# A change to a kernel

A Trainium2 kernel in raw Bass. Each change is traced through the code before it is run; then its result is given, and at the end why.

## The inputs

From the reference program:

~~~python
kernel_name = 'mk_xattn_ffn_d4_seqx_r8_385ab8'
~~~

The reference program's inputs, by name, type and shape:

~~~text
x: float32 [4, 512, 128]
ctx_1024: float32 [4, 32, 128]
mask_BxSxS2_ik1: int32 [4, 512, 32]
mask_BxS2_bk0: bool [4, 32]
L0_xattn_Wq: float32 [128, 128]
L0_xattn_bq: float32 [128]
L0_xattn_Wk: float32 [128, 128]
L0_xattn_bk: float32 [128]
L0_xattn_Wv: float32 [128, 128]
L0_xattn_bv: float32 [128]
L0_xattn_Wo: float32 [128, 128]
L0_xattn_bo: float32 [128]
L0_ffn_w_router: float32 [8, 128]
L0_ffn_w_gate: float32 [256, 128]
L0_ffn_w_down: float32 [8, 128, 256]
L1_xattn_Wq: float32 [128, 128]
L1_xattn_bq: float32 [128]
L1_xattn_Wk: float32 [128, 128]
L1_xattn_bk: float32 [128]
L1_xattn_Wv: float32 [128, 128]
L1_xattn_bv: float32 [128]
L1_ffn_Wg: float32 [128, 8]
L1_ffn_Ws1: float32 [128, 256]
L1_ffn_Ws3: float32 [128, 256]
L1_ffn_Ws2: float32 [256, 128]
L1_ffn_We1: float32 [8, 128, 256]
L1_ffn_We3: float32 [8, 128, 256]
L1_ffn_We2: float32 [8, 256, 128]
L2_xattn_q_w: float32 [128, 128]
L2_xattn_q_b: float32 [128]
L2_xattn_kv_w: float32 [128, 256]
L2_xattn_kv_b: float32 [256]
L2_xattn_proj_w: float32 [128, 128]
L2_xattn_proj_b: float32 [128]
L2_ffn_ln1_g: float32 [128]
L2_ffn_ln1_b: float32 [128]
L2_ffn_w1: float32 [512, 128]
L2_ffn_b1: float32 [512]
L2_ffn_ln2_g: float32 [512]
L2_ffn_ln2_b: float32 [512]
L2_ffn_w2: float32 [128, 512]
L2_ffn_b2: float32 [128]
L3_xattn_w_q: float32 [128, 128]
L3_xattn_b_q: float32 [128]
L3_xattn_w_k: float32 [128, 128]
L3_xattn_b_k: float32 [128]
L3_xattn_w_v: float32 [128, 128]
L3_xattn_b_v: float32 [128]
L3_xattn_w_o: float32 [128, 128]
L3_xattn_b_o: float32 [128]
L3_ffn_Wg: float32 [128, 12]
L3_ffn_Wup: float32 [12, 128, 512]
L3_ffn_bup: float32 [12, 512]
L3_ffn_Wdown: float32 [12, 512, 128]
L3_ffn_bdown: float32 [12, 128]
~~~

## The kernel

This version passes the check below. Parts that the changes do not touch are left out, as marked.

~~~python
import concourse.bass as bass
import numpy as np
from concourse import mybir
from contextlib import ExitStack
F32 = mybir.dt.float32
F16 = mybir.dt.float16
BF16 = mybir.dt.bfloat16
I32 = mybir.dt.int32
U32 = mybir.dt.uint32
U8 = mybir.dt.uint8
ALU = mybir.AluOpType
ACT = mybir.ActivationFunctionType
AX = mybir.AxisListType.X
P = 128
BATCHES, SEQ, KEYS = 4, 512, 32
TILES = SEQ // P
NTILES = BATCHES * TILES
HEADS, DEPTH = 16, 8
QUADS = 4
VCOLS = 36
# ... lines 21 to 26 stand in the diff
MAGIC = float(0x5F3759DF)
W_GATE = 0
W_DOWN0 = W_GATE + 256
W_1 = W_DOWN0 + 2 * E0 * P
W_3 = W_1 + S1 * 256
W_2 = W_3 + S1 * 256
W_UP = W_2 + S1 * 256
# ... lines 34 to 54 left out
class Chain:
    def __init__(self, eng, sem, per, rnd):
        self.eng, self.sem, self.per, self.rnd, self.at = eng, sem, per, rnd, 0
    def then(self, ins, between=None):
        self.at += 1
        ins.then_inc(self.sem, 1)
        if between:
            between()
        self.eng.wait_ge(self.sem, self.rnd * self.per + self.at)
    def done(self):
        assert self.at == self.per, (self.at, self.per)
# ... lines 66 to 69 left out
def build(nc, x, ctx, attw, cols, rows, biases, router, moe_w, mlp_w, bdown, mask1, mask2, consts, out):
    stack = ExitStack()
    with stack:
# ... lines 73 to 78 left out
        X = sb("X", [P, NTILES, P])
# ... lines 80 to 114 left out
        big = sb("big", [P, 2, 4, SEQ])
        sub = [big[:, 0, j, :].rearrange("p (h k) -> p h k", k=KEYS) for j in range(2)]
        prob = [big[:, 0, 2 + j, :] for j in range(2)]
        probT = [big[:, 1, j, :].rearrange("p (c t) -> p c t", t=P) for j in range(2)]
        hh = sb("hh", [P, 2, 4, SEQ], F16)
        hl = sb("hl", [P, 2, 4, SEQ], F16)
# ... lines 121 to 137 left out
        gsum = sb("gsum", [P, TILES])
        gden = sb("gden", [P, TILES])
        gmax = sb("gmax", [P, TILES])
        mask16 = sb("mask16", [P, TILES, E0], F16)
        before = sb("before", [P, TILES + 1, E0], F16)
        cw = sb("cw", [P, TILES, 12])
        acc = o
        bias32 = big[0:1, 1, 2:4, :].rearrange("p a b -> p (a b)")
        inv1 = mx[:, 0, 0:TILES]
        allow, penal, s1a, s1b = (big[:, 1, 2, i * P:(i + 1) * P].rearrange("p (t k) -> p t k", k=KEYS)
# ... lines 148 to 151 left out
        pb = [stack.enter_context(nc.psum_tensor(f"pb{i}", [P, 512], F32)) for i in range(8)]
        hl_f = [hl[:, j, 0:2, :].bitcast(F32).rearrange("p a b -> p (a b)").rearrange("p (c t) -> p c t", t=P)
# ... lines 154 to 158 left out
        shared = ("ln", "xn", "xT_mm", "xT", "q_mm", "q", "scores", "subbed", "exped", "pT_mm", "pT", "av",
# ... lines 160 to 164 left out
        common = ("ln", "xn", "xT_mm", "xT", "xh", "xl", "route_mm", "diff", "gexp", "dve", "cw", "up", "act", "hh",
                  "split", "down", "acc", "x")
        own = {0: ("masks", "count_mm"), 1: ("prod",), 3: ("cwT_mm", "cwT", "bias_mm", "bias")}
        F = {l: sems(f"f{l}", *common, *own[l]) for l in (0, 1, 3)}
        M = sems("m", "ln", "xn", "ln2", "xn2", "xT_mm", "xT", "up", "gelu", "dve", "n", "nT_mm", "nT", "down", "x")
        block = stack.enter_context(nc.Block())
        XADD = {"a0": (A[0]["x"], 1, 0), "f0": (F[0]["x"], 1, 0), "a1": (A[1]["x"], 1, 0), "f1": (F[1]["x"], 1, 0),
                "a2": (A[2]["x"], 1, ROUND0[2]), "f2": (M["x"], 1, 0), "a3": (A[3]["x"], 1, ROUND0[3]),
                "f3": (F[3]["x"], 1, 0)}
        SET = {"a0": (A[0], 0), "f0": (F[0], 0), "a1": (A[1], 0), "f1": (F[1], 0), "a2": (A[2], ROUND0[2]),
               "f2": (M, 0), "a3": (A[3], ROUND0[3]), "f3": (F[3], 0)}
        NEXT = {"a0": "f0", "f0": "a1", "a1": "f1", "f1": "a2", "a2": "f2", "f2": "a3", "a3": "f3", "f3": None}
        def following(stage, b, more):
            return (stage, b + 1) if more else (NEXT[stage], 0)
        ORDER = ["a0", "f0", "a1", "f1", "a2", "f2", "a3", "f3"]
        def stage_wait(eng, stage, b):
            n = ORDER.index(stage)
            if n == 0:
                eng.wait_ge(ld["x"], 16)
            else:
                s, k, done = XADD[ORDER[n - 1]]
                eng.wait_ge(s, (b + 1) * k + done)
# ... lines 187 to 192 stand in the diff
            sp.dma_start(col[:, :], cols).then_inc(ld["small"], 16)
            sp.dma_start(kc[:, :], consts).then_inc(ld["const"], 16)
            sp.dma_start(X[:, :, :], x.rearrange("(t p) d -> p t d", p=P)).then_inc(ld["x"], 16)
            sp.dma_start(aw[:, :, :], attw).then_inc(ld["att"], 16)
            sp.dma_start(row[:, :], rows.to_broadcast([P, R_COLS])).then_inc(ld["small"], 16)
# ... lines 198 to 214 left out
        def _(pool):
# ... lines 216 to 223 left out
            def keys_apart(l):
                pool.wait_ge(pre["kT"], 4)
                for b in range(BATCHES):
                    ins = nc.gpsimd.tensor_tensor(kbd[l][:, b, :, :], bcast(kT[:, l, b, :], 1, HEADS),
                                                  bcast(headm, 2, KEYS), ALU.mult)
# ... lines 229 to 231 left out
            def cut(n, at):
                dst = bass.ds((2 * at + n) * PIECE, PIECE)
                factor = scale64[:, :].to_broadcast([P, PIECE])
                pool.wait_ge(ld_w[n], 16 * (at + 1))
                nc.gpsimd.tensor_tensor(scaled[n][:, :], raw[n][:, :], factor, ALU.mult)
                nc.gpsimd.tensor_tensor(WH[:, dst], raw[n][:, :], factor, ALU.mult)
                pool.drain()
                nc.gpsimd.tensor_tensor(WL[:, dst], scaled[n][:, :], WH[:, dst], ALU.subtract)\
                    .then_inc(w["raw_used"], 1)
            with pool.Fori(0, PIECES // 2) as i:
                cut(0, i)
# ... lines 243 to 248 stand in the diff
            act.wait_ge(ld["small"], 80)
            for n, l in enumerate((0, 1, 2, 3)):
                act.wait_ge(pre["kT_mm"], n + 1)
                A_(kT[:, l, :, :], pb[n % 2][:, 0:P].rearrange("p (b k) -> p b k", k=KEYS), ACT.Identity,
                   bias=col[:, C_BK[l]:C_BK[l] + 1]).then_inc(pre["kT"], 1)
            def turned(stage, b):
                if stage in (None, "f2"):
                    return
                s, r0 = SET[stage]
                act.wait_ge(s["xT_mm"], (b + r0) + 1)
                A_(xnT[:, :], pb[6][:, :], ACT.Copy).then_inc(s["xT"], 1)
                if stage[0] == "f":
                    A_(xh[:, b, :], pb[6][:, :], ACT.Copy).then_inc(s["xh"], 1)
            def query(stage, b):
                if stage is not None and stage[0] == "a":
                    s, r0 = SET[stage]
                    l = int(stage[1])
                    act.wait_ge(s["q_mm"], (b + r0) + 1)
                    A_(qT[:, :], pb[6][:, :], ACT.Identity, bias=col[:, C_BQ[l]:C_BQ[l] + 1]).then_inc(s["q"], 1)
            def heads(l):
# ... lines 269 to 280 left out
                def body(b, left):
                    after = following(f"a{l}", b, left > 0)
                    copy(b, 0)
                    ex(b, 2)
                    copy(b, 1)
                    turned(*after)
                    ex(b, 3)
                    copy(b, 2)
                    query(*after)
                    copy(b, 3)
                    if left:
                        ex(b + 1, 0)
                    act.wait_ge(s["oT_mm"], (b + r0) + 1)
                    A_(oT[:, :], pb[7][:, :], ACT.Copy).then_inc(s["oT"], 1)
                    if left:
                        ex(b + 1, 1)
                    elif l != 2:
                        route_exp(l, 0)
                if l == 0:
                    turned("a0", 0)
                    query("a0", 0)
                ex(0, 0)
                ex(0, 1)
                with act.Fori(0, BATCHES - 2) as b:
                    body(b, 2)
                body(BATCHES - 2, 1)
# ... lines 307 to 324 stand in the diff
                    act.wait_ge(s["route_mm"], b + 1)
                    A_(gexp[:, :, 0:E1], pb[6][:, 0:TILES * E1].rearrange("p (t e) -> p t e", e=E1), ACT.Exp,
                       scale=-1.0).then_inc(s["gexp"], 1)
                else:
# ... lines 329 to 331 left out
            def moe0():
                s = F[0]
                def hidden(b, first=False):
                    for c in range(2):
                        act.wait_ge(s["up"], 2 * b + c + 1)
                        A_(big[:, 0, c, :], pb[c][:, :], ACT.Silu, scale=1.0 / WSCALE).then_inc(s["act"], 1)
                    act.wait_ge(s["act"], 2 * b + 2)
                    if not first:
                        act.wait_ge(s["down"], TILES * b)
                    A_(hh[:, 0, 0:2, :], big[:, 0, 0:2, :], ACT.Copy).then_inc(s["hh"], 1)
                def body(b, more):
                    turned(*following("f0", b, more))
                    query(*following("f0", b, more))
                    if more:
                        route_exp(0, b + 1)
                        hidden(b + 1)
                hidden(0, first=True)
                with act.Fori(0, BATCHES - 1) as b:
                    body(b, True)
                body(BATCHES - 1, False)
            def moe1():
                s = F[1]
                def hidden(b, e, j, at=0):
                    g = S1 * b + e
                    for c in range(2):
                        act.wait_ge(s["up"], 4 * g + 2 * c + 1)
                        A_(big[:, j, at + c, :], pb[c][:, :], ACT.Silu, scale=1.0 / WSCALE).then_inc(s["act"], 1)
                    for c in range(2):
                        act.wait_ge(s["prod"], 2 * g + c + 1)
                        A_(hh[:, j, at + c, :], big[:, j, at + c, :], ACT.Copy).then_inc(s["hh"], 1)
                def pair(b, p, at=0):
                    hidden(b, 2 * p + 1, 1)
                    hidden(b, 2 * p + 2, 0, at)
                def body(b, more):
                    with act.Fori(0, 2) as p:
                        pair(b, p)
                    turned(*following("f1", b, more))
                    pair(b, 2)
                    query(*following("f1", b, more))
                    if more:
                        route_exp(1, b + 1)
                    pair(b, 3, AT_LAST)
                    if more:
                        hidden(b + 1, 0, 0)
                hidden(0, 0, 0)
                with act.Fori(0, BATCHES - 1) as b:
                    body(b, True)
                body(BATCHES - 1, False)
            def moe3():
                s = F[3]
                def hidden(b, e, j):
                    g = E3 * b + e
                    for c in range(4):
                        act.wait_ge(s["up"], 4 * g + c + 1)
                        A_(big[:, j, c, :], pb[c][:, :], ACT.Gelu, scale=1.0 / WSCALE,
                           bias=col[:, bass.ds(C_BUP + 4 * e + c, 1)]).then_inc(s["act"], 1)
                        if c >= 2:
                            act.wait_ge(s["act"], 4 * g + 2 * c - 2)
                            A_(hh[:, j, 2 * c - 4:2 * c - 2, :], big[:, j, 2 * c - 4:2 * c - 2, :], ACT.Copy)\
                                .then_inc(s["hh"], 1)
# ... lines 392 to 397 left out
                def body(b, more):
                    with act.Fori(0, 2) as p:
                        pair(b, p)
                    if more:
                        turned("f3", b + 1)
                    with act.Fori(2, 4) as p:
                        pair(b, p)
                    if more:
                        route_exp(3, b + 1)
                    pair(b, 4)
                    hidden(b, E3 - 1, 1)
                    if more:
                        copy_cwT(b + 1)
                        hidden(b + 1, 0, 0)
# ... lines 412 to 416 left out
            def mlp():
                s = M
                def prep(b):
                    act.wait_ge(s["xT_mm"], b + 1)
                    A_(xnT[:, :], pb[6][:, :], ACT.Identity, scale=col[:, C_G1:C_G1 + 1],
                       bias=col[:, C_B1:C_B1 + 1]).then_inc(s["xT"], 1)
                def gelu(b, t, first=False):
# ... lines 424 to 426 left out
                    A_(big[:, 1, t, :], pb[t][:, :], ACT.Gelu).then_inc(s["gelu"], 1)
                def affine(b, t):
                    act.wait_ge(s["nT_mm"], TILES * b + t + 1)
                    if t >= 2:
                        act.wait_ge(s["down"], TILES * b + t - 1)
# ... lines 432 to 435 left out
                def body(b, left):
                    if left == 0:
                        query("a3", 0)
                    if left:
                        for t in range(TILES):
                            gelu(b + 1, t)
                    for t in range(TILES):
                        affine(b, t)
                    if left > 1:
                        prep(b + 2)
                    elif left:
                        turned("a3", 0)
# ... lines 448 to 460 left out
        def _(pe):
            mm = nc.tensor.matmul
            def pairs(dst, stat, mov, start, stop):
                (sh, sl), (mh, ml) = stat, mov
                mm(dst, sh, mh, start=start, stop=False)
                mm(dst, sl, mh, start=False, stop=False)
                return mm(dst, sh, ml, start=False, stop=stop)
# ... lines 468 to 496 left out
            def first_product(stage, b):
# ... lines 498 to 505 left out
                n, at = ((E0, 0), (E1, E0), None, (E3, E0 + E1))[l]
# ... lines 507 to 511 left out
            def heads(l):
# ... lines 513 to 556 left out
                def body(b, left):
                    after = following(f"a{l}", b, left > 0)
                    turn(b, 0)
                    scores(b, 2)
                    turn(b, 1)
                    values(b, 0)
                    turn_normal(*after)
                    scores(b, 3)
                    turn(b, 2)
                    values(b, 1)
                    first_product(*after)
                    turn(b, 3)
                    values(b, 2)
                    if left:
                        scores_next(b + 1, 0)
                    values(b, 3)
                    if left:
                        scores_next(b + 1, 1)
                    turn_values(b)
                    pe.wait_ge(s["oT"], (b + r0) + 1)
                    project(b)
# ... lines 578 to 590 left out
            def single():
                s = A[1]
                def body(b, more):
                    pe.wait_ge(s["q"], b + 1)
                    for t in range(TILES):
                        ins = mm(pb[0][:, t * KEYS:(t + 1) * KEYS], qT[:, t * P:(t + 1) * P],
                                 kT[:, 1, b, :], start=True, stop=True)
                    ins.then_inc(s["scores"], 1)
                    turn_normal(*following("a1", b, more))
                    pe.wait_ge(s["exped"], b + 1)
                    for t in range(TILES):
                        ins = nc.tensor.transpose(pb[1][0:KEYS, t * P:(t + 1) * P], s1a[:, t, :], ident)
                    ins.then_inc(s["pT_mm"], 1)
                    first_product(*following("a1", b, more))
                    pe.wait_ge(s["pT"], b + 1)
                    for t in range(TILES):
                        ins = mm(pb[4][:, t * P:(t + 1) * P], p1T[:, t * P:(t + 1) * P], v1[:, b, :],
                                 start=True, stop=True)
                    ins.then_inc(s["av"], 1)
                with pe.Fori(0, BATCHES - 1) as b:
                    body(b, True)
                body(BATCHES - 1, False)
            def moe0():
# ... lines 614 to 623 left out
                def up(b):
                    pe.wait_ge(s["xl"], b + 1)
                    for c in range(2):
                        pairs(pb[c][:, :], gate_w[c], (xh[:, b, :], xl[:, b, :]), True, True).then_inc(s["up"], 1)
                def down(b, t):
                    if t == 0:
                        pe.wait_ge(s["split"], b + 1)
                    if t >= 2:
                        pe.wait_ge(s["acc"], E0 * (TILES * b + t - 1))
                    for n in range(2):
                        for c in range(2):
                            at = W_DOWN0 + c * E0 * P + n * 512
                            tok = slice(t * P, (t + 1) * P)
                            ins = pairs(pb[2 + 2 * (t % 2) + n][:, :], (hh[:, 0, c, tok], hl[:, 0, c, tok]),
                                        (WH[:, at:at + 512], WL[:, at:at + 512]), c == 0, c == 1)
                    ins.then_inc(s["down"], 1)
                def body(b, more):
                    down(b, 0)
                    down(b, 1)
                    turn_normal(*following("f0", b, more))
                    down(b, 2)
                    first_product(*following("f0", b, more))
                    if more:
                        up(b + 1)
                    down(b, 3)
                    if more:
                        count(b + 1)
# ... lines 651 to 655 left out
                with pe.Fori(0, BATCHES - 1) as b:
                    body(b, True)
                body(BATCHES - 1, False)
            def wpair(at, n=P):
                return WH[:, bass.ds(at, n)], WL[:, bass.ds(at, n)]
            def moe1():
                s = F[1]
                def up(b, e, guard=True):
                    g = S1 * b + e
                    for c in range(2):
                        for i, base in enumerate((W_1, W_3)):
                            if guard and i:
                                pe.wait_ge(s["prod"], 2 * g + c - 1)
                            elif guard:
# ... lines 670 to 681 stand in the diff
                    up(b, 2 * p + 1)
                    down(b, 2 * p, 0)
                    up(b, 2 * p + 2)
                    down(b, 2 * p + 1, 1)
                def body(b, more):
                    with pe.Fori(0, 2) as p:
                        pair(b, p)
                    turn_normal(*following("f1", b, more))
                    pair(b, 2)
                    first_product(*following("f1", b, more))
                    pair(b, 3)
# ... lines 693 to 699 stand in the diff
                with pe.Fori(0, BATCHES - 1) as b:
                    body(b, True)
                body(BATCHES - 1, False)
            def moe3():
                s = F[3]
                def up(b, e, guard=True):
                    g = E3 * b + e
                    for c in range(4):
                        if guard:
                            pe.wait_ge(s["act"], 4 * g - 3 + c)
                        pairs(pb[c][:, :], wpair(W_UP + e * 512 + c * P),
                              (xh[:, b, :], xl[:, b, :]), True, True).then_inc(s["up"], 1)
                def down(b, e, j):
                    pe.wait_ge(s["split"], E3 * b + e + 1)
                    for t in range(TILES):
                        tok = slice(t * P, (t + 1) * P)
                        for c in range(4):
                            ins = pairs(pb[4 + j][:, tok], (hh[:, j, c, tok], hl[:, j, c, tok]),
                                        wpair(W_DOWN3 + e * 512 + c * P), c == 0, c == 3)
                    ins.then_inc(s["down"], 1)
# ... lines 720 to 730 left out
                def pair(b, p):
                    up(b, 2 * p + 1)
                    down(b, 2 * p, 0)
                    up(b, 2 * p + 2)
                    down(b, 2 * p + 1, 1)
                def body(b, more):
                    with pe.Fori(0, 2) as p:
                        pair(b, p)
                    if more:
                        turn_normal("f3", b + 1)
                    pair(b, 2)
                    if more:
                        first_product("f3", b + 1)
                    with pe.Fori(3, 5) as p:
                        pair(b, p)
                    up(b, E3 - 1)
                    if more:
                        turn_weights(b + 1)
                    down(b, E3 - 2, 0)
                    if more:
                        bias(b + 1)
                        up(b + 1, 0)
                    down(b, E3 - 1, 1)
# ... lines 754 to 760 left out
                with pe.Fori(0, BATCHES - 1) as b:
                    body(b, True)
                body(BATCHES - 1, False)
            def mlp():
# ... lines 765 to 780 left out
                def down(b, t):
                    dst = pb[7][:, t * P:(t + 1) * P]
                    for i in range(2):
                        mm(dst, ones16[0:1, :], bias16[0:1, i, B_2:B_2 + P], start=i == 0, stop=False)
                    pe.wait_ge(s["nT"], TILES * b + t + 1)
                    for c in range(4):
                        ins = mm(dst, hl_f[t % 2][:, c, :], wq[:, 1, c * P:(c + 1) * P],
                                 start=False, stop=c == 3)
                    ins.then_inc(s["down"], 1)
                def body(b, left):
                    if left == 0:
                        first_product("a3", 0)
                    if left:
                        for t in range(TILES):
                            up(b + 1, t)
                    for t in range(TILES):
                        turn(b, t)
                        if t:
                            down(b, t - 1)
                    down(b, TILES - 1)
                    if left > 1:
                        transposes(6, xn, s["xn2"], s["xT_mm"], b + 2)
                    elif left:
                        turn_normal("a3", 0)
# ... lines 805 to 822 left out
        def _(dve):
            ts_ = nc.vector.tensor_scalar
            tt = nc.vector.tensor_tensor
# ... lines 826 to 828 left out
            ch = Chain(dve, pre["dve"], 0, 0)
            for n, l in enumerate((0, 1, 2, 3)):
# ... lines 831 to 833 left out
                if l == 1:
                    tt(v1[:, :, :], src[0:KEYS, :].rearrange("p (b d) -> p b d", d=P),
                       bcast(row[0:KEYS, bv], 1, BATCHES), ALU.add).then_inc(pre["v"], 1)
# ... lines 837 to 839 left out
                tt(vrep[:, :, :], src[:, :].rearrange("p (b d) -> p b d", d=P), bcast(row[:, bv], 1, BATCHES),
                   ALU.add).then_inc(pre["v"], 1)
# ... lines 842 to 850 left out
            tt(bias16[:, 1, :], bias32, bias16[:, 0, :], ALU.subtract).then_inc(pre["bias"], 1)
            def ln_step(k, base, ln, src, dst, done, n=P, small=norm_x):
                stats, mean, var, rstd, tmp4 = (small[i] for i in ("stats", "mean", "var", "rstd", "tmp"))
                me, se, mo, so = (stats[:, :, i] for i in (1, 2, 4, 5))
                if k > 1:
                    dve.wait_ge(ln, base + k)
# ... lines 857 to 880 left out
                ins.then_inc(ln if k < 16 else done, 1)
            def prep(stage, b, *steps):
                if stage is None:
                    return
                s, r0 = SET[stage]
                for k in steps:
                    if k == 0:
                        stage_wait(dve, stage, b)
                    ln_step(k, LN_COUNT * (b + r0), s["ln"], lambda t: X[:, TILES * b + t, :],
                            lambda t: xn[:, t, :], s["xn"])
            def ahead(stage):
                low_part(int(stage[1]), 0)
                steps, route = {"f0": (13, route0), "f1": (12, route1), "f3": (14, route3)}[stage]
                for k in range(steps):
                    route(0, k)
            def heads(l):
                s, r0 = A[l], ROUND0[l]
                def softmax(b, t, between=lambda: None):
                    dve.wait_ge(s["scores"], TILES * (b + r0) + t + 1)
                    src = pb[t % 2][:, :].rearrange("p (h k) -> p h k", k=KEYS)
                    nc.vector.reduce_max(mx[:, t % 2, :], src, AX).then_inc(s["dve"], 1)
# ... lines 902 to 905 left out
                    tt(sub[t % 2], src, bcast(mx[:, t % 2, :], 2, KEYS), ALU.subtract).then_inc(s["subbed"], 1)
                def norm(b, t, between=lambda: None):
# ... lines 908 to 911 left out
                    nc.vector.reciprocal(rinv[:, :, :], src[:, :, 32:36]).then_inc(s["dve2"], 1)
                    between()
                    dve.wait_ge(s["dve2"], TILES * (b + r0) + t + 1)
                    tt(o[:, t, :].rearrange("p (c g d) -> p c g d", g=4, d=DEPTH),
                       src[:, :, 0:32].rearrange("p c (g d) -> p c g d", d=DEPTH),
                       bcast(rinv[:, :, :], 3, DEPTH), ALU.mult).then_inc(s["normed"], 1)
                def free(b):
                    dve.wait_ge(s["xT_mm"], (b + r0) + 1)
                def body(b, left):
                    def ln(*steps):
                        if left > 1:
                            prep(f"a{l}", b + 2, *steps)
                        elif left:
                            prep(NEXT[f"a{l}"], 0, *steps)
                        elif l == 2:
                            for step in steps:
                                prep2(0, 17 + step)
                    softmax(b, 2, lambda: ln(0))
                    ln(1, 2)
                    norm(b, 0, lambda: ln(3))
                    ln(4)
                    softmax(b, 3, lambda: ln(5))
                    ln(6)
                    norm(b, 1, lambda: ln(7))
                    ln(8)
                    norm(b, 2, lambda: ln(9))
                    ln(10)
                    if left:
                        softmax(b + 1, 0, lambda: ln(11))
                        ln(12)
                        norm(b, 3, lambda: ln(13))
                        softmax(b + 1, 1, lambda: ln(14))
                        free(b + 1)
                        ln(15, 16)
                    else:
                        norm(b, 3, lambda: ln(11))
                        ln(12, 13, 14, 15, 16)
# ... lines 949 to 951 left out
                    tt(X[:, bass.ds(TILES * b, TILES), :], pb[7][:, :].rearrange("p (t d) -> p t d", d=P),
                       X[:, bass.ds(TILES * b, TILES), :], ALU.add).then_inc(s["x"], 1)
                if l == 0:
                    prep("a0", 0, *range(17))
                prep(f"a{l}", 1, *range(8))
                softmax(0, 0, lambda: prep(f"a{l}", 1, *range(8, 12)))
                softmax(0, 1, lambda: prep(f"a{l}", 1, 12, 13))
                prep(f"a{l}", 1, 14)
                free(0)
                prep(f"a{l}", 1, 15, 16)
                with dve.Fori(0, BATCHES - 2) as b:
                    body(b, 2)
                body(BATCHES - 2, 1)
                body(BATCHES - 1, 0)
# ... lines 966 to 1001 stand in the diff
                dve.wait_ge(s["xh"], b + 1)
                tt(xl[:, b, :], xnT[:, :], xh[:, b, :], ALU.subtract).then_inc(s["xl"], 1)
            def choose(k, score, n):
                it = bcast(iota[:, 0:n], 1, TILES)
# ... lines 1006 to 1010 left out
                elif k == 2:
                    ins = tt(pick[:, :, 0:n], it, bcast(topi[:, :, 0], 2, n), ALU.is_equal)
                elif k in (3, 5):
                    ins = tt(gtmp[:, :, 0:n], it, bcast(topi[:, :, (k - 1) // 2], 2, n), ALU.is_equal)
                else:
                    ins = tt(pick[:, :, 0:n], pick[:, :, 0:n], gtmp[:, :, 0:n], ALU.add)
                return ins
            def add_expert(s, b, e, n, bank, weights, aside, slot):
                dve.wait_ge(s["down"], n * b + e + 1)
                if e:
                    dve.wait_ge(s["acc"], n * b + e)
                for t in range(TILES):
                    ins = stt(acc[:, t, :], pb[bank][:, t * P:(t + 1) * P], weights(t), acc[:, t, :],
                              ALU.mult, ALU.add)
                    if t == TILES - 1:
                        ins.then_inc(s["acc"], 1)
                    aside(slot + t)
            def add_batch(s, b, count):
                dve.wait_ge(s["acc"], count * (b + 1))
                xs = X[:, bass.ds(TILES * b, TILES), :]
                tt(xs, acc[:, :, :], xs, ALU.add).then_inc(s["x"], 1)
# ... lines 1032 to 1035 left out
            def route0(b, k):
                if k == 0:
                    dve.wait_ge(F[0]["route_mm"], b + 1)
                    nc.vector.reduce_max(gmax[:, :], logits0, AX).then_inc(F[0]["dve"], 1)
                elif k == 1:
                    dve.wait_ge(F[0]["dve"], STEPS0 * b + 1)
                    tt(g0, logits0, bcast(gmax[:, :], 2, E0), ALU.subtract).then_inc(F[0]["diff"], 1)
                elif k == 2:
                    dve.wait_ge(F[0]["gexp"], b + 1)
                    nc.vector.reduce_sum(gsum[:, :], e0_, AX).then_inc(F[0]["dve"], 1)
# ... lines 1046 to 1052 left out
                elif k < 13:
                    t = k - 9
                    dve.wait_ge(F[0]["dve"], STEPS0 * b + k - 1)
                    tt(before[:, t + 1, :], before[:, t, :], mask16[:, t, :], ALU.add)\
# ... lines 1057 to 1061 left out
                else:
                    dve.wait_ge(F[0]["dve"], STEPS0 * b + k - 2)
                    if k == 14:
                        ins = tt(pk0, pk0, tm0, ALU.mult)
                    elif k == 15:
                        ins = tt(g0, e0_, pk0, ALU.mult)
                    elif k == 16:
                        ins = nc.vector.reduce_sum(gmax[:, :], g0, AX)
                    elif k == 17:
                        ins = stt(gden[:, :], gsum[:, :], 1e-6, gmax[:, :], ALU.mult, ALU.add)
                    elif k == 18:
                        ins = ts_(gsum[:, :], gden[:, :], WSCALE, None, ALU.mult)
# ... lines 1074 to 1136 left out
            def small_preparations(ch):
                dve.wait_ge(pre["abs_mm"], 1)
                ch.then(ts_(qs[:, 0, :], pb[7][:, 64:66], 1.0 / (512 * P), 1e-5, ALU.mult, ALU.max))
                ch.then(nc.vector.reciprocal(qs[:, 1, :], qs[:, 0, :]))
                ch.then(nc.vector.reciprocal(qs[:, 2, :], qs[:, 1, :]))
                for i in range(2):
                    sc, inv = qs[:, 1, i:i + 1], qs[:, 2, i:i + 1]
                    t0, t1 = big[:, 1, 2, :], big[:, 1, 3, :]
                    ch.then(ts_(t0, mw[:, i, :], sc, 0.5, ALU.mult, ALU.is_gt))
                    ch.then(ts_(t1, mw[:, i, :], sc, -0.5, ALU.mult, ALU.is_lt))
                    ch.then(tt(t0, t0, t1, ALU.subtract))
                    ch.then(stt(t1, t0, inv, mw[:, i, :], ALU.mult, ALU.subtract))
                    tt(wq[:, i, :], mw[:, i, :], t1, ALU.add).then_inc(pre["quant"], 1)
                    dve.wait_ge(pre["quant"], i + 1)
                dve.wait_ge(ld["bd"], 16)
                ts_(bd[:, :], bd[:, :], WSCALE, None, ALU.mult).then_inc(pre["quant"], 1)
                dve.wait_ge(ld["m2"], 16)
                for b in range(BATCHES):
                    ins = ts_(m2b[:, b, :, :], bcast(m2[:, b, :], 1, HEADS), -1e30, None, ALU.mult)
                ch.then(ins)
            def moe0():
                s = F[0]
                def split(b):
                    dve.wait_ge(s["hh"], b + 1)
                    tt(hl[:, 0, 0:2, :], big[:, 0, 0:2, :], hh[:, 0, 0:2, :], ALU.subtract).then_inc(s["split"], 1)
                def aside(b, more, slot):
                    if slot < 8:
                        prep(*following("f0", b, more), slot + 9)
# ... lines 1165 to 1170 left out
                    elif more and slot == 31:
                        split(b + 1)
                def add(b, more, t):
                    dve.wait_ge(s["down"], TILES * b + t + 1)
                    for n in range(E0):
                        at = 2 + 2 * (t % 2) + n // 4
                        src, weight = pb[at][:, (n % 4) * P:(n % 4 + 1) * P], cw[:, t, n:n + 1]
                        if n == 0:
                            ins = ts_(acc[:, t, :], src, weight, None, ALU.mult)
                        else:
                            dve.wait_ge(s["acc"], E0 * (TILES * b + t) + n)
                            ins = stt(acc[:, t, :], src, weight, acc[:, t, :], ALU.mult, ALU.add)
                        ins.then_inc(s["acc"], 1)
                        aside(b, more, E0 * t + n)
                def body(b, more):
                    prep(*following("f0", b, more), *range(9))
                    dve.wait_ge(s["cw"], b + 1)
                    for t in range(TILES):
                        add(b, more, t)
                    add_batch(s, b, TILES * E0)
                    if more:
                        for k in range(13, 21):
                            route0(b + 1, k)
                ch = Chain(dve, pre["dve"], 0, 0)
                abs_sums(ch)
                split(0)
# ... lines 1197 to 1199 left out
                small_preparations(ch)
                with dve.Fori(0, BATCHES - 1) as b:
                    body(b, True)
                body(BATCHES - 1, False)
            def moe1():
                s = F[1]
                def begin(b, first=False):
                    dve.wait_ge(s["cw"], b + 1)
                    nc.vector.tensor_copy(cw[:, :, 0:E1], gate[:, :, 0:E1])
                    if not first:
# ... lines 1210 to 1217 stand in the diff
                        dve.wait_ge(s["act"], 2 * (S1 * b + e) + c + 1)
# ... lines 1219 to 1229 stand in the diff
                            prep(*following("f1", b, more), slot)
                        elif more and slot == 20:
                            low_part(1, b + 1)
                        elif more and 30 <= slot < 42:
                            route1(b + 1, slot - 30)
                    def weights(e):
                        if e < E1:
                            return lambda t: cw[:, t, e:e + 1]
                        return lambda t: 1.0 / (3.0 * WSCALE)
                    for e in range(S1):
                        last = e == S1 - 1
                        if not last:
# ... lines 1242 to 1259 stand in the diff
            def moe3():
                s = F[3]
                def begin(b, first=False):
                    nc.vector.tensor_copy(cw[:, :, 0:E3], gate[:, :, :])
# ... lines 1264 to 1269 left out
                def split(b, e, j, half):
                    at = slice(2 * half, 2 * half + 2)
                    dve.wait_ge(s["hh"], 2 * (E3 * b + e) + half + 1)
                    ins = tt(hl[:, j, at, :], big[:, j, at, :], hh[:, j, at, :], ALU.subtract)
                    if half:
                        ins.then_inc(s["split"], 1)
                def body(b, more):
                    def aside(slot):
                        if not more:
                            return
                        if slot < 17:
                            prep("f3", b + 1, slot)
# ... lines 1282 to 1287 left out
                    for e in range(E3):
                        after = (b, e + 1) if e < E3 - 1 else (b + 1, 0)
                        for half in range(2):
                            if e < E3 - 1 or more:
                                split(*after, (e + 1) % 2, half)
                            aside(6 * e + half)
                        add_expert(s, b, e, E3, 4 + e % 2, lambda t: cw[:, t, e:e + 1], aside, 6 * e + 2)
# ... lines 1295 to 1297 left out
                for half in range(2):
                    split(0, 0, 0, half)
                dve.wait_ge(s["cw"], 1)
                begin(0, first=True)
                with dve.Fori(0, BATCHES - 1) as b:
                    body(b, True)
                body(BATCHES - 1, False)
            def prep2(b, step):
                if step < 17:
                    prep("f2", b, step)
# ... lines 1308 to 1311 left out
            def mlp():
                s = M
                def hidden_step(b, k):
                    if k < 2:
                        dve.wait_ge(s["gelu"], TILES * b + 2 * k + 2)
                    ln_step(k, 15 * b, s["dve"], lambda t: big[:, 1, t, :], None, None, 512, norm_h)
                def hidden_norm(b, t):
                    if t == 0:
                        dve.wait_ge(s["dve"], 15 * (b + 1))
                    ts_(big[:, 0, t, :], big[:, 1, t, :], norm_h["mean"][:, t:t + 1], norm_h["rstd"][:, t:t + 1],
                        ALU.subtract, ALU.mult).then_inc(s["n"], 1)
                def add(b):
                    dve.wait_ge(s["down"], TILES * b + TILES)
                    xs = X[:, bass.ds(TILES * b, TILES), :]
                    tt(xs, pb[7][:, :].rearrange("p (t d) -> p t d", d=P), xs, ALU.add).then_inc(s["x"], 1)
                def statistics(b, ahead, steps):
# ... lines 1328 to 1334 left out
                def body(b, left):
                    def ahead(step):
                        if left > 1:
                            prep2(b + 2, step)
                        else:
                            prep("a3", 0, step)
                    for t in range(TILES):
                        hidden_norm(b, t)
                        if left:
                            ahead(t)
                    if left:
                        statistics(b + 1, ahead, 34 if left > 1 else 17)
                    add(b)
# ... lines 1348 to 1422 left out
~~~

## The check

Each version is built for the chip and then run in the instruction-level simulator with its race detector on. The run must end, and the outputs must be finite and agree with the reference within bounds. A version can fail by a data race, a semaphore race, a deadlock, NaN or inf, wrong values, a read of memory that it has not written, or a refusal by the build. The simulator fills memory that was never written with NaN and refuses most reads of bytes that still belong to an earlier tile.

## Change 1, to the kernel above

~~~diff
--- before.py
+++ after.py
@@ -21,6 +21,7 @@
 E0, E1, E3 = 8, 8, 12
 S1 = E1 + 1
 AT_LAST = 2
+BANK_LAST = 7
 CAPACITY = -(-BATCHES * SEQ * 5 // (E0 * 4))
 WSCALE = 64.0
 EPS = 1e-5
@@ -187,6 +188,8 @@
         def last_stage_wait(eng, b):
             s, k, done = XADD[ORDER[STAGES - 1]]
             eng.wait_ge(s, (b + 1) * k + done)
+        def place(e):
+            return (0, AT_LAST) if e == S1 - 1 else (e % 2, 0)
         @block.sync
         def _(sp):
             sp.dma_start(ctxT[:, :, :, :], ctx).then_inc(ld["small"], 16)
@@ -243,6 +246,13 @@
                 cut(1, i)
             pool.wait_ge(A[0]["x"], BATCHES)
             keys_apart(2)
+            s = F[1]
+            with pool.Fori(0, BATCHES) as b:
+                for e in range(S1):
+                    j, at = place(e)
+                    pool.wait_ge(s["hh"], 2 * (S1 * b + e) + 2)
+                    nc.gpsimd.tensor_tensor(hl[:, j, at:at + 2, :], big[:, j, at:at + 2, :], hh[:, j, at:at + 2, :],
+                                            ALU.subtract).then_inc(s["split"], 1)
         @block.scalar
         def _(act):
             A_ = nc.scalar.activation
@@ -307,18 +317,20 @@
                 body(BATCHES - 1, 0)
             def single():
                 s = A[1]
-                def body(b, more):
+                def body(b, left):
+                    after = following("a1", b, left > 0)
                     act.wait_ge(s["subbed"], b + 1)
                     A_(s1a[:, :, :], s1b[:, :, :], ACT.Exp).then_inc(s["exped"], 1)
-                    turned(*following("a1", b, more))
-                    query(*following("a1", b, more))
+                    turned(*after)
                     act.wait_ge(s["pT_mm"], b + 1)
                     A_(p1T[:, :], pb[1][0:KEYS, :], ACT.Copy).then_inc(s["pT"], 1)
-                    if not more:
+                    query(*after)
+                    if not left:
                         route_exp(1, 0)
-                with act.Fori(0, BATCHES - 1) as b:
-                    body(b, True)
-                body(BATCHES - 1, False)
+                with act.Fori(0, BATCHES - 2) as b:
+                    body(b, 2)
+                body(BATCHES - 2, 1)
+                body(BATCHES - 1, 0)
             def route_exp(l, b):
                 s = F[l]
                 if l == 1:
@@ -670,12 +682,13 @@
                                 pe.wait_ge(s["act"], 2 * g + c - 1)
                             pairs(pb[2 * i + c][:, :], wpair(base + e * 256 + c * P),
                                   (xh[:, b, :], xl[:, b, :]), True, True).then_inc(s["up"], 1)
-                def down(b, e, j, at=0):
+                def down(b, e, j, at=0, bank=None):
+                    bank = 4 + j if bank is None else bank
                     pe.wait_ge(s["split"], S1 * b + e + 1)
                     for t in range(TILES):
                         tok = slice(t * P, (t + 1) * P)
                         for c in range(2):
-                            ins = pairs(pb[4 + j][:, tok], (hh[:, j, at + c, tok], hl[:, j, at + c, tok]),
+                            ins = pairs(pb[bank][:, tok], (hh[:, j, at + c, tok], hl[:, j, at + c, tok]),
                                         wpair(W_2 + e * 256 + c * P), c == 0, c == 1)
                     ins.then_inc(s["down"], 1)
                 def pair(b, p):
@@ -693,7 +706,7 @@
                     if more:
                         pe.wait_ge(s["xl"], b + 2)
                         up(b + 1, 0)
-                    down(b, S1 - 1, 0, AT_LAST)
+                    down(b, S1 - 1, 0, AT_LAST, BANK_LAST)
                 pe.wait_ge(w["raw_used"], PIECES_L1)
                 pe.wait_ge(s["xl"], 1)
                 up(0, 0, guard=False)
@@ -966,36 +979,46 @@
             def single():
                 s = A[1]
                 isq = float(np.float32(1.0) / np.sqrt(np.float32(P)))
-                def body(b, more):
+                def body(b, left):
                     def ln(*steps):
-                        prep(*following("a1", b, more), *steps)
+                        if left > 1:
+                            prep("a1", b + 2, *steps)
+                        elif left:
+                            prep("f1", 0, *steps)
                     ch = Chain(dve, s["dve"], 7, b)
                     ch.then(ts_(allow[:, :, :], m1[:, bass.ds(TILES * b, TILES), :], 0.0, None, ALU.not_equal))
                     ch.then(ts_(penal[:, :, :], allow[:, :, :], 1e10, -1e10, ALU.mult, ALU.add))
-                    ln(0, 1)
                     dve.wait_ge(s["scores"], b + 1)
                     ch.then(stt(s1b[:, :, :], pb[0][:, 0:P].rearrange("p (t k) -> p t k", k=KEYS), isq,
-                                allow[:, :, :], ALU.mult, ALU.mult), lambda: ln(2))
-                    ch.then(tt(allow[:, :, :], s1b[:, :, :], penal[:, :, :], ALU.add), lambda: ln(3))
-                    ch.then(nc.vector.reduce_max(gmax[:, :], allow[:, :, :], AX), lambda: ln(4))
+                                allow[:, :, :], ALU.mult, ALU.mult))
+                    ch.then(tt(allow[:, :, :], s1b[:, :, :], penal[:, :, :], ALU.add))
+                    ch.then(nc.vector.reduce_max(gmax[:, :], allow[:, :, :], AX))
                     tt(s1b[:, :, :], allow[:, :, :], bcast(gmax[:, :], 2, KEYS), ALU.subtract)\
                         .then_inc(s["subbed"], 1)
-                    ln(*range(5, 17))
+                    ln(*range(7))
                     dve.wait_ge(s["exped"], b + 1)
-                    ch.then(nc.vector.reduce_sum(gsum[:, :], s1a[:, :, :], AX))
-                    ch.then(nc.vector.reciprocal(inv1[:, :], gsum[:, :]))
+                    ch.then(nc.vector.reduce_sum(gsum[:, :], s1a[:, :, :], AX), lambda: ln(7))
+                    ch.then(nc.vector.reciprocal(inv1[:, :], gsum[:, :]), lambda: ln(8))
                     ch.done()
-                    if not more:
+                    ln(*range(9, 15))
+                    if left:
+                        dve.wait_ge(s["xT_mm"], b + 2)
+                    ln(15, 16)
+                    if not left:
                         ahead("f1")
                     dve.wait_ge(s["av"], b + 1)
                     for t in range(TILES):
                         ins = stt(X[:, TILES * b + t, :], pb[4][:, t * P:(t + 1) * P], inv1[:, t:t + 1],
                                   X[:, TILES * b + t, :], ALU.mult, ALU.add)
                     ins.then_inc(s["x"], 1)
+                prep("a1", 1, *range(15))
+                dve.wait_ge(s["xT_mm"], 1)
+                prep("a1", 1, 15, 16)
                 dve.wait_ge(ld["m1"], 16)
-                with dve.Fori(0, BATCHES - 1) as b:
-                    body(b, True)
-                body(BATCHES - 1, False)
+                with dve.Fori(0, BATCHES - 2) as b:
+                    body(b, 2)
+                body(BATCHES - 2, 1)
+                body(BATCHES - 1, 0)
             def low_part(l, b):
                 s = F[l]
                 dve.wait_ge(s["xT"], b + 1)
@@ -1210,8 +1233,6 @@
                         dve.wait_ge(s["x"], b)
                     nc.vector.memset(acc[:, :, :], 0.0).then_inc(s["diff"], 1)
                     dve.wait_ge(s["diff"], b + 1)
-                def place(e):
-                    return (0, AT_LAST) if e == S1 - 1 else (e % 2, 0)
                 def multiply(b, e):
                     j, at = place(e)
                     for c in range(2):
@@ -1219,11 +1240,6 @@
                         dve.wait_ge(s["up"], 4 * (S1 * b + e) + 2 * c + 2)
                         stt(big[:, j, at + c, :], pb[2 + c][:, :], 1.0 / WSCALE, big[:, j, at + c, :],
                             ALU.mult, ALU.mult).then_inc(s["prod"], 1)
-                def split(b, e):
-                    j, at = place(e)
-                    dve.wait_ge(s["hh"], 2 * (S1 * b + e) + 2)
-                    tt(hl[:, j, at:at + 2, :], big[:, j, at:at + 2, :], hh[:, j, at:at + 2, :], ALU.subtract)\
-                        .then_inc(s["split"], 1)
                 def body(b, more):
                     def aside(slot):
                         if slot < 17:
@@ -1242,18 +1258,13 @@
                             multiply(b, e + 1)
                         elif more:
                             multiply(b + 1, 0)
-                        add_expert(s, b, e, S1, 4 + e % 2, weights(e), aside, 5 * e)
-                        if not last:
-                            split(b, e + 1)
-                        elif more:
-                            split(b + 1, 0)
+                        add_expert(s, b, e, S1, BANK_LAST if last else 4 + e % 2, weights(e), aside, 5 * e)
                         aside(5 * e + 4)
                     add_batch(s, b, S1)
                     if more:
                         begin(b + 1)
                 begin(0, first=True)
                 multiply(0, 0)
-                split(0, 0)
                 with dve.Fori(0, BATCHES - 1) as b:
                     body(b, True)
                 body(BATCHES - 1, False)
~~~

### Trace

1. The diff in order.
 - `BANK_LAST = 7`; `place(e)` is hoisted to kernel scope: slots (e%2, 0), and (0, 2) for e = 8.
 - Pool gains a loop over 4 batches × 9 experts: waits F[1] `hh`, reads `big` and `hh`, writes `hl`, increments `split`.
 - ACT `single`: the query moves behind the `p1T` copy; the loop is peeled to 2+1+1.
 - PE `down`: expert 8 writes `pb[7]` rather than `pb[4]`.
 - DVE `single`: the norm runs two batches ahead, with a prologue for batch 1 and waits on `xT_mm`.
 - DVE `moe1`: `split` is deleted; expert 8 is read from bank 7.

2. Legality of the Pool op. `nc.gpsimd.tensor_tensor(hl..., big..., hh..., ALU.subtract)` has only SBUF operands, all based on `sb` tensors. The Trainium skill bars GpSimd from PSUM only (PSUM page, rule 3); none here is PSUM. Shape is [P,2,512] on all three. `s`, `place` and `F` are all bound before use.

3. Does Pool read finished data? For g = 9b+e it waits `hh >= 2g+2`. ACT does two copies per expert, so that value means both copies of g, each issued after `act.wait_ge(s["prod"], 2g+c+1)`. So DVE's product into `big` and the ACT copy both precede. First: g=0 waits 2; middle g=13 waits 28; last g=35 waits 72 = 36×2. Closed.

4. Can ACT's next Silu overwrite `big` while Pool still reads it? Removing the DVE split removes its program order. Slot j=0, at=0 is rewritten by e+2. Silu(e+2) waits `up`; PE issues `up(2p+2)` after `down(2p)`, and `down(2p)` begins with `pe.wait_ge(s["split"], ...e+1)`. For the odd slot, `up(2p+3)` is in the next pair, after `down(2p+1)`. Across batches: `up(b+1,0)` reuses the slot of e=6, and `down(6)` is earlier in pair 3; `up(b+1,1)` follows `down(7)`. Slot (0,2) is reused a full batch later. Every write follows the Pool read through `split`.

5. Can `hh` or `hl` be overwritten while PE reads it in `down(e)`? The writers for e+2 are ACT (behind `prod` of e+2) and Pool (behind `hh` of e+2). On DVE `multiply(b, e+1)` opens iteration e, so `multiply(e+2)` opens iteration e+1, after `add_expert(e)` which waits `down >= 9b+e+1`. Hence prod(e+2) follows down(e) complete, and that in turn followed split(e), so Pool's read of `hh` is covered too. For e=0 of the next batch, `multiply(b+1,0)` opens iteration 8, after add 7; its slot was last used by e=6. Closed.

6. Which order now protects the down banks? Formerly split(e+2) came after add(e+1). Now down(e+2) into `pb[4+e%2]` follows prod(e+2), whose DVE instruction is queued after the four `stt` of add(e). These four carry only one increment, on t=3, and multiply(e+2) does not wait for it. The Trainium skill calls VectorE's queue strict FIFO, and a next op starts after the pipeline empties; the caution about stale data concerns reading results back, whereas here the earlier ops' PSUM reads are at stake. The later op's increment therefore comes after these reads. Expert 8 would be the exception: multiply(b+1,0) precedes add(8), so bank 4 would be rewritten by down(b+1,0) too early. It now uses bank 7, with banks 4 and 5 last held by e=6 and e=7, already added. Sound.

7. Who else uses `pb[7]`? Printed users: `heads` (`oT`, projection), `small_preparations` in f0, `mlp`. The f0 read ends before DVE reaches moe1, whose products gate down(0,8). Rewriting by down(b+1,8) follows prod of that expert, queued after add(b,8). Afterwards a2's `turn_values(0)` transposes `o`, made by DVE `norm` after moe1. Its wait line is left out, but it consumes `normed`. No f1 line printed uses bank 7 otherwise.

8. Deadlock in moe1? End of batch: PE up(8), down(7), up(b+1,0), down(8). DVE: multiply(8), add(7), multiply(b+1,0), add(8). ACT: hidden(8), hidden(b+1,0). up(b+1,0) needs `act`/`prod` of expert 8, which precede; down(8) needs Pool, which needs only `hh`. Pool reaches its loop after the cuts and `A[0]["x"] >= 4`, both finished without f1 on the printed lines. The `split` counts run in g order from Pool alone, so no mixed increments.

9. a1 norm schedule. Batch 0 is prepared in moe0 (`following("f0",3,False)`). Prologue prepares batch 1: steps 0–14, `xT_mm >= 1`, 15–16. Body 0 prepares 2, body 1 prepares 3, body 2 prepares f1 batch 0, body 3 none. Steps per body: range(7), 7, 8, 9–14, 15, 16 = 17. `stage_wait`: a1 batch 3 needs F[0] x ≥ 4, already met; f1 batch 0 needs A[1] x ≥ 1, given by body 0. Chain increments: two masks, s1b, allow, max, sum, reciprocal = 7, matching `per`.

10. Is `xn` overwritten early, or does the new wait hang? Steps 15–16 in body b wait `xT_mm >= b+2`: 2, 3, 4. PE body b issues `turn_normal` for b+1 after scores(b), needing `xn` count b+2, given by the prologue or body b-1. So body 2 waits 4, reached by PE body 2. `heads` places its own `free` at the same point, between 14 and 15. Met each time.

11. ACT reorder. PE issues pT transposes before `first_product`, then waits `pT`. ACT now does turned, p1T, query: p1T needs only `pT_mm`, query needs `q_mm`; neither depends on the other backwards. `pb[6]` is rewritten by the next `turn_normal` after PE's `q >= b+1` wait. In body 3 `after` is f1 batch 0: turned gives xT and xh, DVE's `ahead("f1")` runs low_part, PE routes, ACT `route_exp` follows p1T. Then PE waits pT, already copied. No cycle.

12. PSUM in a1: scores(b+1) into `pb[0]` waits q(b+1), produced after PE's `exped >= b+1`, hence after DVE's read. av(b+1) into `pb[4]` follows subbed(b+1), queued after the `stt` reads of b. Ordered.

13. Nothing found fails. The riskiest new access is Pool's read of `big`/`hh` beside ACT's rewriting; `pe.wait_ge(s["split"], S1 * b + e + 1)` ahead of the next `up` closes it. Residual risk lies in the left-out waits around bank 7. The forecast is a pass.

Verdict before the run: it passes the check (chance of passing: 84 in 100).

### Result

The version passed the check.

## Why change 1 passed

A near version failed with a data race:

~~~text
PsumBankConflict: PSUM bank conflict (core 0): PE WRITE(pb4) and the earlier DVE READ(pb4) both use PSUM bank 4, partitions 0-31, and nothing orders them: the earlier instruction is DVE instruction #843 and engine PE is only synchronized with DVE instructions through #837.
[cut]
~~~

From that version to this one:

~~~diff
--- before.py
+++ after.py
@@ -22,4 +22,5 @@
 S1 = E1 + 1
 AT_LAST = 2
+BANK_LAST = 7
 CAPACITY = -(-BATCHES * SEQ * 5 // (E0 * 4))
 WSCALE = 64.0
@@ -682,10 +683,11 @@
                             pairs(pb[2 * i + c][:, :], wpair(base + e * 256 + c * P),
                                   (xh[:, b, :], xl[:, b, :]), True, True).then_inc(s["up"], 1)
-                def down(b, e, j, at=0):
+                def down(b, e, j, at=0, bank=None):
+                    bank = 4 + j if bank is None else bank
                     pe.wait_ge(s["split"], S1 * b + e + 1)
                     for t in range(TILES):
                         tok = slice(t * P, (t + 1) * P)
                         for c in range(2):
-                            ins = pairs(pb[4 + j][:, tok], (hh[:, j, at + c, tok], hl[:, j, at + c, tok]),
+                            ins = pairs(pb[bank][:, tok], (hh[:, j, at + c, tok], hl[:, j, at + c, tok]),
                                         wpair(W_2 + e * 256 + c * P), c == 0, c == 1)
                     ins.then_inc(s["down"], 1)
@@ -705,5 +707,5 @@
                         pe.wait_ge(s["xl"], b + 2)
                         up(b + 1, 0)
-                    down(b, S1 - 1, 0, AT_LAST)
+                    down(b, S1 - 1, 0, AT_LAST, BANK_LAST)
                 pe.wait_ge(w["raw_used"], PIECES_L1)
                 pe.wait_ge(s["xl"], 1)
@@ -1257,5 +1259,5 @@
                         elif more:
                             multiply(b + 1, 0)
-                        add_expert(s, b, e, S1, 4 + e % 2, weights(e), aside, 5 * e)
+                        add_expert(s, b, e, S1, BANK_LAST if last else 4 + e % 2, weights(e), aside, 5 * e)
                         aside(5 * e + 4)
                     add_batch(s, b, S1)
~~~

The weakest place is the turn of a batch in `moe1`. DVE issues `multiply(b + 1, 0)` before `add_expert` of expert 8. PE's `down(b + 1, 0)` waits only for `split`, which Pool now raises behind `hh` and `prod`. That chain covers DVE up to `multiply(b + 1, 0)`, not the four `stt` reads of expert 8 behind it.

In the near version expert 8 used `4 + e % 2`, bank 4, the bank `down(b + 1, 0)` writes. The message reports a PE write against an earlier DVE read of `pb4`, DVE being known only through #837 and the read being #843. It names no experts, but only expert 8's bank differs between the two versions. The write of `down(b, S1 - 1, 0, AT_LAST)` is itself ordered after expert 6's reads by expert 8's own products, which leaves this pair; #837 then fits the second product of `multiply(b + 1, 0)`.

`down(b, S1 - 1, 0, AT_LAST, BANK_LAST)` and `BANK_LAST if last else 4 + e % 2` move expert 8 to bank 7. Bank 4 was then last read for expert 6, before `multiply(b + 1, 0)`. Bank 7 is next written by expert 8 of the following batch, whose products queue after those reads.

The original kernel kept bank 4 safe because DVE itself ran `split(b + 1, 0)` after `add_expert`. The deciding rule is in the message: nothing may leave two engines on one bank and quadrant unordered. The PSUM page of the Trainium skill states the same rule for the chip.

The trace in hindsight. The forecast was right. Step 6 decided it: it saw that `multiply(b+1,0)` precedes `add(8)`, so bank 4 would be rewritten early, and that bank 7 removes this. The near run's message fits that reading. No step's conclusion is false here, though step 6 says too much in "a next op starts after the pipeline empties": a next op that is not held starts earlier, and the argument needs only the queue order, on which the message's "through #837" also counts. Steps 7 and 8 rested partly on left-out lines: the wait in `turn_values`, other users of bank 7, and what feeds the cuts on Pool. The pass settles these for the simulator: no conflict on bank 7 and no deadlock was reported.

To carry over. When work that raises a semaphore moves from one engine to another, list what that engine's program order had placed before the increment, and check that each PSUM bank the waiting engine rewrites is still ordered after its last read.
